# A change to a kernel

A Trainium2 kernel in raw Bass. Each change is traced through the code before it is run; then its result is given, and at the end why.

## The inputs

From the reference program:

~~~python
kernel_name = 'mk_conv_preact_d2_conv_nchw256_4965d5'
~~~

The reference program's inputs, by name, type and shape:

~~~text
x: float32 [8, 256, 56, 56]
L0_conv_dw_off_w: float32 [256, 1, 7, 7]
L0_conv_dw_off_b: float32 [256]
L0_conv_pw_off_w: float32 [18, 256, 1, 1]
L0_conv_pw_off_b: float32 [18]
L0_conv_dw_msk_w: float32 [256, 1, 7, 7]
L0_conv_dw_msk_b: float32 [256]
L0_conv_pw_msk_w: float32 [9, 256, 1, 1]
L0_conv_pw_msk_b: float32 [9]
L0_conv_weight: float32 [256, 256, 3, 3]
L0_conv_bias: float32 [256]
L1_conv_conv_w: float32 [256, 1024]
L1_conv_gamma: float32 [256]
L1_conv_beta: float32 [256]
~~~

## The kernel

This version passes the check below. Parts that the changes do not touch are left out, as marked.

~~~python
from contextlib import ExitStack
# ... lines 2 to 7 stand in the diff
ACT = mybir.ActivationFunctionType
B, C, H, W = 8, 256, 56, 56
P = 128
CH = C // P
HW = H * W
ROWS = 8
NG = H // ROWS
GP = ROWS * W
TROWS = 2
NT = ROWS // TROWS
TP = TROWS * W
K = 9
# ... lines 20 to 31 stand in the diff
SPLIT = 5 * NT
UH = H // 2
# ... lines 34 to 48 stand in the diff
    with ExitStack() as ctx:
        def sb(name, shape, dt=F32):
            return ctx.enter_context(nc.sbuf_tensor(name, shape, dt))
# ... lines 52 to 58 stand in the diff
        bias_s = sb("bias_s", [P, CH])
        gamma_s = sb("gamma_s", [P, CH])
        beta_s = sb("beta_s", [P, CH])
        ident = sb("ident", [P, P])
        sel = sb("sel", [P, NO])
# ... lines 64 to 72 stand in the diff
        clamped = sb("clamped", [TP, NT, 2 * K])
        cell_i = sb("cell_i", [TP, NT, 2 * K], I32)
# ... lines 75 to 87 left out
        slots_all = sb("slots", [P, SLOTS, 4, C])
        slots = slots_all[0:TP]
        comb = sb("comb", [TP, SBUFS, C])
# ... lines 91 to 99 stand in the diff
        ybuf = sb("ybuf", [P, 2, GP])
        st_y = sb("st_y", [P, CH, B * NG, 6])
        bn = sb("bn", [P, CH, 8])
        banks = [ctx.enter_context(nc.psum_tensor(f"bank{i}", [P, 512], F32)) for i in range(8)]
# ... lines 104 to 118 stand in the diff
        z_ready = sem("z_ready")
        z_copied = sem("z_copied")
        off_ready = sem("off_ready")
        front_dve = sem("front_dve")
        idx_ready = sem("idx_ready")
        idx_staged = sem("idx_staged")
        slot_claimed = sem("slot_claimed")
        sp_passed, dve_passed, pe_passed = sem("sp_passed"), sem("dve_passed"), sem("pe_passed")
# ... lines 127 to 131 left out
        combined = sem("combined")
        comb_read = sem("comb_read")
        samp_ready = sem("samp_ready")
        samp_copied = sem("samp_copied")
# ... lines 136 to 142 stand in the diff
        x1_normed = sem("x1_normed")
        x1_extended = sem("x1_extended")
        y_mm = sem("y_mm")
        y_chain = sem("y_chain")
        y_ready = sem("y_ready")
        rows_free = sem("rows_free")
        ybuf_free = sem("ybuf_free")
# ... lines 150 to 167 stand in the diff
            return n // NT, n % NT
# ... lines 169 to 186 stand in the diff
            last_front()
            second_image(B - 2)
# ... lines 189 to 196 left out
        def _(sp):
# ... lines 198 to 213 left out
            ):
                sp.dma_start(dst, src).then_inc(loaded, 16)
# ... lines 216 to 238 stand in the diff
                        sp.sem_inc(sp_passed, 1)
# ... lines 240 to 257 stand in the diff
                    sp.dma_start(x1_v[bass.ds(bb, 1), :, :, bass.ds(j * GP, GP)]
# ... lines 259 to 301 stand in the diff
                    return
                g = bb * NG + j
                ring = g % RING
                pool.wait_ge(idx_ready, g + 1 + PRIMED)
                def stage_indices(buf, n_staged):
                    nc.gpsimd.tensor_copy(buf[:].rearrange("p t k -> p (t k)"),
                                          idx_ring[:, bass.ds(ring, 1), :].rearrange("p a n -> p (a n)"))\
# ... lines 309 to 315 stand in the diff
                        stage_indices(idx_b, 2)
                    buf = idx_a if n < SPLIT else idx_b
                    pool.wait_ge(combined, after_combined(g, n - SLOTS))
                    pool.sem_inc(slot_claimed, 1)
                    pool.indirect_dma_start(
                        slots[:, n % SLOTS, :, :].rearrange("p s c -> p (s c)"), None,
                        tables[bp].rearrange("e s c -> e (s c)"),
                        bass.IndirectOffsetOnAxis(ap=buf[:, t, k:k + 1], axis=0),
                    ).then_inc(gathered[n % SLOTS], 16)
# ... lines 325 to 339 stand in the diff
            dve.sem_inc(combined, SLOTS)
            dve.wait_ge(setup_dve, 1)
            dve.wait_ge(loaded, N_LOADS * 16)
            for c in range(CH):
                for kx in range(KS):
                    for f, lo, hi in ((0, 0, 2 * K), (1, 2 * K, NO)):
                        n = hi - lo
                        taps = dw_tmp[:, f, c, :].rearrange("p (y x) -> p y x", x=KS)[:, :, kx:kx + 1]
# ... lines 348 to 355 stand in the diff
                                                   dwb_s[:, f, c:c + 1], None, ALU.add)
            last.then_inc(setup_dve, 1)
            src = [l1_tmp[:, i * CH * C:(i + 1) * CH * C].rearrange("p (m o) -> p m o", m=CH) for i in range(3)]
            sums = l1_tmp[:, 3 * CH * C:5 * CH * C].rearrange("p (a m o) -> p a m o", a=2, m=CH)
            scale = 0.5 / 16
# ... lines 361 to 368 left out
            for i, s in ((1, scale), (2, scale), (3, scale), (4, -scale)):
                last = nc.vector.tensor_scalar(w_l1[:, :, i, :], w_l1[:, :, i, :], s, None, ALU.mult)
            last.then_inc(setup_dve, 1)
            dve.wait_ge(setup_pe, 1)
            nc.vector.tensor_tensor(bias_row, off_ps[0:TP, 0:NO], pwb_tmp, ALU.add).then_inc(setup_dve, 1)
            dve.wait_ge(setup_dve, 6)
# ... lines 375 to 380 stand in the diff
                dve.sem_inc(dve_passed, 1)
                nc.vector.bn_aggr(q[:, 0:2], stats).then_inc(s["dve"], 1)
                dve.wait_ge(s["dve"], n * 5 + 1)
                nc.vector.scalar_tensor_tensor(q[:, 1:2], q[:, 0:1], q[:, 0:1], q[:, 1:2],
                                               ALU.mult, ALU.add).then_inc(s["dve"], 1)
                dve.wait_ge(s["pe"], n + 1)
                nc.vector.tensor_copy(q[:, 2:4], stat_ps[kind]).then_inc(s["dve"], 1)
                dve.wait_ge(s["dve"], n * 5 + 3)
                nc.vector.scalar_tensor_tensor(q[:, 6:7], q[:, 2:3], q[:, 2:3], q[:, 3:4],
                                               ALU.mult, ALU.subtract).then_inc(s["dve"], 1)
                dve.wait_ge(s["std"], n + 1)
                nc.vector.reciprocal(q[:, 4:5], q[:, 7:8]).then_inc(s["dve"], 1)
# ... lines 393 to 410 stand in the diff
                def after(i):
                    dve.wait_ge(front_dve, first + i)
                dve.wait_ge(off_ready, f + 1 + PRIMED)
                nc.vector.tensor_tensor(pos[:], off_ps[0:TP, 0:NT * NO].rearrange("p (t o) -> p t o", o=NO),
                                        base[:, bass.ds(j * NT, NT), :], ALU.add).then_inc(front_dve, 1)
# ... lines 416 to 427 left out
                nc.vector.tensor_tensor(frac[:], clamped[:], cell[:], ALU.subtract).then_inc(front_dve, 1)
                nc.vector.scalar_tensor_tensor(row_f[:], cell[:, :, 0:K], float(TS), cell[:, :, K:2 * K],
                                               ALU.mult, ALU.add).then_inc(front_dve, 1)
                after(8)
                nc.vector.tensor_scalar(frac0[:], frac[:], -1.0, 1.0, ALU.mult, ALU.add).then_inc(front_dve, 1)
# ... lines 433 to 439 stand in the diff
                nc.vector.tensor_tensor(my[:, 0], frac0[:, :, 0:K], pos[:, :, 2 * K:NO], ALU.mult)\
                    .then_inc(front_dve, 1)
                after(11)
                for cy in range(2):
                    for cx in range(2):
                        dst = wt_ring[:, bass.ds(ring, 1), 2 * cy + cx, :].rearrange("p a (t k) -> p (a t) k", t=NT)
                        last = nc.vector.tensor_tensor(dst, my[:, cy], (frac if cx else frac0)[:, :, K:2 * K],
# ... lines 447 to 468 left out
            def last_front():
                indices_and_weights(B * NG - 1, NG - 1)
            def step(fb, bb, lb, j, fp, bp, last=False):
# ... lines 472 to 477 stand in the diff
                            second_layer(lb, j, m)
                    return
# ... lines 480 to 485 stand in the diff
                        second_layer(lb, j, Y_AT.index(k - 1))
                if not last:
                    first_tap(g + 1)
                dve.wait_ge(tap_done, g * K + K + PRIMED)
                dve.wait_ge(xres_loaded, g * 16 + 16)
# ... lines 491 to 498 left out
            def second_layer(lb, j, m):
                done = lb * (CH * NG * 3) + j * (CH * 3) + 3 * m
# ... lines 501 to 503 left out
                for odd in range(2):
                    ins = nc.vector.scalar_tensor_tensor(
# ... lines 506 to 540 left out
            for m in range(CH):
                dve.wait_ge(bn_std, 4 * CH)
                nc.vector.tensor_tensor(bn[:, m, 5:6], bn[:, m, 0:1], bn[:, m, 4:5], ALU.mult).then_inc(bn_std, 1)
            for m in range(CH):
                dve.wait_ge(bn_std, 5 * CH)
# ... lines 546 to 556 stand in the diff
            def std(kind, n):
                s, q = norm[kind], nrm[kind]
# ... lines 559 to 574 stand in the diff
                    act.wait_ge(gathered[n % SLOTS], g * (GATHERS // SLOTS * 16) + 16 * (n // SLOTS + 1))
                    act.wait_ge(comb_read, g * GATHERS + (n + 1))
                    nc.scalar.mul(comb[:, n % SBUFS, :], slots[:, n % SLOTS, 0, :], wts0[:, t, k:k + 1])\
                        .then_inc(product, 1)
            def first_tap(g):
# ... lines 580 to 585 left out
                act.wait_ge(wts0_staged, g + 1)
# ... lines 587 to 604 stand in the diff
                    for i in range(ZS):
                        part = slice(32 * i, 32 * i + 32)
# ... lines 607 to 609 left out
                def copy_u():
                    act.wait_ge(u_ready, lb * (NG + 1) + (j + 2))
                    half_rows(bass.ds(j * UR + (1 + UR), UR))
                if lb is not None:
# ... lines 614 to 629 stand in the diff
                            act.wait_ge(samp_ready, g * K + (k + 1))
                        else:
                            act.wait_ge(comb_read, g * GATHERS + (SBUFS + NT * (k + 1)))
                        act.wait_ge(tap_done, g * K + k + PRIMED)
                        nc.scalar.copy(samp[:, c, :], samp_ps[c][:, 0:GP]).then_inc(samp_copied, 1)
                for k in range(K):
                    if k + 1 < K:
# ... lines 637 to 649 stand in the diff
                    nc.scalar.activation(x1img[:, m, cols], x1img[:, m, cols], ACT.Identity,
                                         bias=nrm[f"m{m}"][:, 5:6], scale=nrm[f"m{m}"][:, 4:5])\
                        .then_inc(x1_normed, 1)
# ... lines 653 to 657 left out
            def second_image(b):
# ... lines 659 to 668 left out
                act.wait_ge(y_ready, b * (CH * NG) + PRIMED)
                act.wait_ge(u_ready, b * (NG + 1) + 1)
# ... lines 671 to 677 stand in the diff
            act.wait_ge(bn_std, CH)
            for m in range(CH):
                nc.scalar.activation(bn[:, m, 2:3], bn[:, m, 1:2], ACT.Sqrt, bias=eps_s[:, 0:1], scale=1.0)\
# ... lines 681 to 690 stand in the diff
            pe.wait_ge(loaded, N_LOADS * 16)
            pe.wait_ge(setup_dve, 2)
            for f, lo, hi in ((0, 0, 2 * K), (1, 2 * K, NO)):
                for c in range(CH):
                    last = nc.tensor.matmul(off_ps[0:TP, lo:hi], dwb_wide[:, f, c, :], pw_s[:, c, lo:hi],
# ... lines 696 to 698 left out
            for primed in (rows_turned, off_ready, z_ready, tap_done):
                pe.sem_inc(primed, PRIMED)
            pe.wait_ge(setup_dve, SETUP_DVE)
            def stat(kind, n):
                s = norm[kind]
# ... lines 704 to 736 stand in the diff
                    for t in range(NT):
                        ins = nc.tensor.matmul(off_ps[0:TP, t * NO:(t + 1) * NO],
                                               z_s[:, t * TP:(t + 1) * TP], sel[:], start=True, stop=True)
                    ins.then_inc(off_ready, 1)
# ... lines 741 to 750 stand in the diff
                    if m == 0:
                        pe.wait_ge(y_ready, lb * (CH * NG) + j * CH + PRIMED)
                    else:
                        pe.wait_ge(y_ready, lb * (CH * NG) + j * CH + 1 + PRIMED)
                    for c in range(CH):
                        ins = nc.tensor.matmul(y_ps[:, 0:GP], w_l1[:, c, 0, m * P:(m + 1) * P],
# ... lines 757 to 769 left out
                def turn_samples(k):
                    for c in range(CH):
                        pe.wait_ge(samp_copied, g * (2 * K) + 2 * k + PRIMED)
                        for t in range(NT):
                            n = k * NT + t
                            pe.wait_ge(combined, after_combined(g, n))
                            ins = nc.tensor.transpose(samp_ps[c][:, t * TP:(t + 1) * TP],
# ... lines 777 to 781 left out
                def tap(k):
# ... lines 783 to 785 left out
                    for m in range(CH):
                        for c in range(CH):
                            ins = nc.tensor.matmul(out_ps[m][:, 0:GP], w_def[:, c, k, m * P:(m + 1) * P],
                                                   samp[:, c, :], start=(k == 0 and c == 0),
                                                   stop=(k == K - 1 and c == CH - 1))
                    ins.then_inc(tap_done, 1)
                for k in range(K):
# ... lines 793 to 807 stand in the diff
                    pe.wait_ge(u_copied, b * (4 * (NG + 1) + 1) + PRIMED)
                else:
                    pe.wait_ge(u_copied, b * (4 * (NG + 1) + 1) + piece * 4 + 1 + PRIMED)
                for m in range(CH):
                    for i in range(4 * CH):
                        q, c = i // CH, i % CH
                        pix = x1img[:, c, cols].rearrange("p (r a w d) -> p a d r w", a=2, d=2, w=UH)
                        ins = nc.tensor.matmul(off_ps[:, UCOL + m * UR * UH:UCOL + (m + 1) * UR * UH],
# ... lines 816 to 823 left out
def kernel(**inputs):
# ... lines 825 to 827 left out
    a = {k: np.asarray(v) for k, v in inputs.items()}
# ... lines 829 to 835 stand in the diff
        "dw": np.stack([a["L0_conv_dw_off_w"].reshape(C, KS * KS), a["L0_conv_dw_msk_w"].reshape(C, KS * KS)])
            .reshape(2, CH, P, KS * KS).transpose(2, 0, 1, 3),
# ... lines 838 to 864 left out
~~~

## The check

Each version is built for the chip and then run in the instruction-level simulator with its race detector on. The run must end, and the outputs must be finite and agree with the reference within bounds. A version can fail by a data race, a semaphore race, a deadlock, NaN or inf, wrong values, a read of memory that it has not written, or a refusal by the build. The simulator fills memory that was never written with NaN and refuses most reads of bytes that still belong to an earlier tile.

## Change 1, to the kernel above

~~~diff
--- before.py
+++ after.py
@@ -2,6 +2,7 @@
 import concourse.bass as bass
 from concourse import mybir
 F32 = mybir.dt.float32
+F32R = mybir.dt.float32r
 I32 = mybir.dt.int32
 U32 = mybir.dt.uint32
 ALU = mybir.AluOpType
@@ -20,12 +21,18 @@
 NO = 3 * K
 KS = 7
 PAD = KS // 2
-WP = W + 2 * PAD
 ZS = 4
-ZX = W + ZS - 1
+ZX = W + ZS
 ZW = ROWS * ZX
-TS = H + 2
-TE = -(-TS * TS // TP) * TP
+ABOVE = ROWS - PAD
+NP = (ABOVE + H + PAD) // ROWS
+WR = ROWS + 2 * PAD
+WC = W + 2 * PAD + 2
+TS = W + 2
+TR = NP * ROWS + 1
+TE = TR * TS
+WRITTEN = NP * 64
+ZEROS = 6
 GATHERS = K * NT
 SLOTS = 9
 SBUFS = 6
@@ -34,15 +41,16 @@
 UR = ROWS // 2
 UP = UH + 2
 UCOL = 128
-Y_AT = (4, 5)
+U_AT = 0
+Z_AT = K - KS
+Y_AT = (1, 3)
 RING = NG + 1
 EPS = 1e-5
 PRIMED = 1
-def build(nc, x, pw, pwb, dw, dwb, wdef, bias, wl1, gamma, beta, ident_in, sel_in, gavg_in, grid_in, out):
+def build(nc, x, xp, pw, pwb, dw, dwb, wdef, bias, wl1, gamma, beta, ident_in, sel_in, gavg_in, grid_in, out):
     tables = [nc.dram_tensor(f"table{i}", (TE, 4, C), F32, kind="Internal").ap() for i in range(2)]
     x1_d = nc.dram_tensor("x1_d", (B, C, HW), F32, kind="Internal").ap()
     y_d = nc.dram_tensor("y_d", (B, C, HW), F32, kind="Internal").ap()
-    x_v = x.rearrange("b (m p) h w -> b p m (h w)", p=P)
     x1_v = x1_d.rearrange("b (m p) n -> b p m n", p=P)
     y_v = y_d.rearrange("b (m p) n -> b p m n", p=P)
     out_v = out.rearrange("b (m p) h w -> b p m (h w)", p=P)
@@ -52,7 +60,8 @@
         def sem(name):
             return ctx.enter_context(nc.semaphore(name))
         w_def = sb("w_def", [P, CH, K, C])
-        w_z = sb("w_z", [P, CH, KS, 2, P])
+        w_zh = sb("w_zh", [P, CH, KS, 2, P], F32R)
+        w_zl = sb("w_zl", [P, CH, KS, 2, P], F32R)
         w_l1 = sb("w_l1", [P, CH, 5, C])
         pw_s = sb("pw_s", [P, CH, NO])
         dwb_s = sb("dwb_s", [P, 2, CH])
@@ -64,9 +73,14 @@
         gavg = sb("gavg", [P, P])
         base = sb("base", [TP, NG * NT, NO])
         eps_s = sb("eps_s", [P, 1])
-        raw = sb("raw", [P, HW])
-        xpad = sb("xpad", [P, CH, WP, ZX + ZS])
-        stage = sb("stage", [P, CH, ROWS, W])
+        raw = sb("raw", [P, CH, ROWS, W])
+        ahead = sb("ahead", [P, CH, GP])
+        keep = sb("keep", [P, NG])
+        edge_b = sb("edge_b", [P, CH, NG])
+        low_b = sb("low_b", [P, CH])
+        xn = sb("xn", [P, CH, ROWS, W])
+        win_h = sb("win_h", [P, CH, WR, WC], F32R)
+        win_l = sb("win_l", [P, CH, WR, WC], F32R)
         rows_t = sb("rows_t", [W, ROWS, C])
         z_s = sb("z_s", [P, GP])
         pos = sb("pos", [TP, NT, NO])
@@ -91,9 +105,10 @@
         samp = sb("samp", [P, CH, GP])
         xres = sb("xres", [P, CH, GP])
         x1img = sb("x1img", [P, CH, HW + GP])
-        st_n = sb("st_n", [P, NG, 6])
+        NORMS = ("n0", "n1", "m0", "m1")
+        st_n = sb("st_n", [P, CH, NG, 6])
         st_m = sb("st_m", [P, CH, NG, 6])
-        nrm = {k: sb(f"nrm_{k}", [P, 8]) for k in ("n", "m0", "m1")}
+        nrm = {k: sb(f"nrm_{k}", [P, 8]) for k in NORMS}
         upad = sb("upad", [P, CH, 1 + UR * (NG + 1), UP])
         vert = sb("vert", [P, ROWS, UP])
         resized = sb("resized", [P, ROWS, W])
@@ -104,15 +119,23 @@
         z_ps, out_ps, samp_ps, y_ps = banks[0], banks[2:4], banks[4:6], banks[1]
         off_ps, rows_ps = banks[6], banks[7]
         u_ps = off_ps[:, UCOL:UCOL + CH * UR * UH].rearrange("p (m r w) -> p m r w", m=CH, w=UH)
-        stat_ps = {"n": off_ps[:, 496:498], "m0": off_ps[:, 500:502], "m1": off_ps[:, 504:506]}
+        stat_ps = {k: off_ps[:, 496 + 4 * i:498 + 4 * i] for i, k in enumerate(NORMS)}
         loaded = sem("loaded")
         setup_dve = sem("setup_dve")
         setup_pe = sem("setup_pe")
         zero_src = sem("zero_src")
         zeroed = sem("zeroed")
         raw_loaded = sem("raw_loaded")
-        norm = {k: {s: sem(f"{k}_{s}") for s in ("dve", "pe", "std", "ready", "done")} for k in ("n", "m0", "m1")}
-        staged = sem("staged")
+        norm = {k: {s: sem(f"{k}_{s}") for s in ("dve", "pe", "std", "ready")} for k in NORMS}
+        edges_ready = sem("edges_ready")
+        img0_loaded = sem("img0_loaded")
+        ahead_loaded = sem("ahead_loaded")
+        ahead_read = sem("ahead_read")
+        shifted = sem("shifted")
+        low_ready = sem("low_ready")
+        xn_ready = sem("xn_ready")
+        high_ready = sem("high_ready")
+        rest_ready = sem("rest_ready")
         rows_turned = sem("rows_turned")
         rows_copied = sem("rows_copied")
         table_written = [sem(f"table_written{i}") for i in range(2)]
@@ -136,7 +159,6 @@
         tap_done = sem("tap_done")
         xres_loaded = sem("xres_loaded")
         x1_ready = sem("x1_ready")
-        x1_stats = sem("x1_stats")
         x1_stored = sem("x1_stored")
         u_ready = sem("u_ready")
         u_copied = sem("u_copied")
@@ -150,18 +172,26 @@
         y_stored = [sem(f"y_stored{i}") for i in range(2)]
         bn_chain = sem("bn_chain")
         bn_std = sem("bn_std")
-        in_y = [sem(f"in_y{m}") for m in range(CH)]
-        in_x1 = [sem(f"in_x1{m}") for m in range(CH)]
+        in_y = [sem(f"in_y{i}") for i in range(4)]
+        in_x1 = [sem(f"in_x1{i}") for i in range(4)]
         relu_done = sem("relu_done")
         sum_done = sem("sum_done")
-        out_stored = [sem(f"out_stored{m}") for m in range(CH)]
+        out_stored = [sem(f"out_stored{i}") for i in range(4)]
+        QP = HW // 2
+        def y_quarter(i):
+            return slots_flat[:, i * QP:(i + 1) * QP]
+        def x1_quarter(i):
+            return x1img[:, i // 2, i % 2 * QP:(i % 2 + 1) * QP]
         N_LOADS = 16
-        SETUP_DVE = 7
+        SETUP_DVE = 10
         l1_tmp = slots_all[:, 0:6, :, :].rearrange("p s a c -> p (s a c)")
-        zeros = slots_all[:, 6:9, :, :].rearrange("p s a c -> p (s a c)")
+        slots_flat = slots_all[:].rearrange("p s a c -> p (s a c)")
+        zeros = slots_flat[:, 5 * CH * C:5 * CH * C + C]
+        img0 = slots_flat[:, SLOTS * 4 * C - CH * HW:].rearrange("p (j m n) -> p j m n", j=NG, m=CH)
         dw_tmp = x1img[:, 0, 0:2 * CH * KS * KS].rearrange("p (f c k) -> p f c k", f=2, c=CH)
         pwb_tmp = x1img[0:TP, 0, 512:512 + NO]
-        grid_tmp = x1img[0:TP, 1, 0:NG * NT * NO].rearrange("p (t o) -> p t o", o=NO)
+        w_z = x1img[:, 1, 0:CH * KS * 2 * P].rearrange("p (c k h n) -> p c k h n", c=CH, k=KS, h=2)
+        grid_tmp = x1img[0:TP, 0, 2100:2100 + NG * NT * NO].rearrange("p (t o) -> p t o", o=NO)
         dwb_wide = x1img[:, 0, 1024:1024 + 2 * CH * TP].rearrange("p (f c n) -> p f c n", f=2, c=CH)
         bias_row = x1img[0:TP, 0, 2048:2048 + NO]
         def gather_no(n):
@@ -169,18 +199,18 @@
         def after_combined(g, n):
             return g * GATHERS + (SLOTS + n + 1)
         def schedule(eng, norm_image, second_image, step, first_tap=lambda g: None, last_front=lambda: None):
-            norm_image(0)
+            norm_image(0, 0)
             step(0, None, None, 0, 0, None)
             with eng.Fori(1, NG) as j:
                 step(0, None, None, j, 0, None)
-            norm_image(1)
+            norm_image(1, 1)
             first_tap(0)
             with eng.Fori(0, NG) as j:
                 step(1, 0, None, j, 1, 0)
             with eng.Fori(0, (B - 2) // 2) as pair:
                 for i in range(2):
                     b = pair * 2 + (i + 1)
-                    norm_image(b + 1)
+                    norm_image(b + 1, i)
                     second_image(b - 1)
                     with eng.Fori(0, NG) as j:
                         step(b + 1, b, b - 1, j, i, 1 - i)
@@ -216,23 +246,56 @@
             for i in range(3):
                 sp.dma_start(l1_tmp[:, i * CH * C:(i + 1) * CH * C].rearrange("p (m o) -> p m o", m=CH),
                              wl1[1 + i].rearrange("(m p) o -> p m o", p=P)).then_inc(loaded, 16)
+            sp.dma_start(img0, x[0:NG].rearrange("g p m n -> p g m n")).then_inc(img0_loaded, 16)
             sp.wait_ge(zero_src, 1)
             for table in tables:
-                sp.dma_start(table.rearrange("(p n) s c -> p n (s c)", p=TP),
-                             slots[:, SLOTS - 1:SLOTS].rearrange("p n s c -> p n (s c)")
-                             .broadcast_to((TP, TE // TP, 4 * C))).then_inc(zeroed, 16)
-            def norm_image(b):
-                for c in range(CH):
-                    sp.wait_ge(norm["n"]["done"], 2 * b + c + PRIMED)
-                    sp.dma_start(raw[:, :], x_v[bass.ds(b, 1), :, c, :].rearrange("b p n -> p (b n)"))\
-                        .then_inc(raw_loaded, 16)
+                rows = table.rearrange("(r e) s c -> r e s c", e=TS)
+                for dy in range(2):
+                    for dx in range(2):
+                        span = rows[1 - dy:TR - dy, :, 2 * dy + dx, :]
+                        span = span[:, TS - 2:TS, :] if dx else span[:, 0:TS:TS - 1, :]
+                        sp.dma_start(span, zeros[0:TR - 1, :].rearrange("p (a c) -> p a c", a=1)
+                                     .broadcast_to((TR - 1, 2, C))).then_inc(zeroed, 16)
+                    sp.dma_start(rows[dy * (TR - 1), :, 2 * dy:2 * dy + 2, :],
+                                 zeros[0:TS, :].rearrange("p (a c) -> p a c", a=1).broadcast_to((TS, 2, C)))\
+                        .then_inc(zeroed, 16)
+            def load_piece(n):
+                sp.wait_ge(xn_ready, n + PRIMED)
+                sp.sem_inc(sp_passed, 1)
+                sp.dma_start(raw[:].rearrange("p m r w -> p (m r w)"),
+                             xp[bass.ds(n % (B * NP), 1)].rearrange("a p n -> p (a n)")).then_inc(raw_loaded, 16)
+            def store_rows(fb, piece, fp):
+                n = fb * NP + piece
+                sp.wait_ge(rows_copied, n * 4 + 4 + PRIMED)
+                if not isinstance(fb, int):
+                    sp.wait_ge(combined, (fb - 1) * (NG * GATHERS) + SLOTS)
+                for dy in range(2):
+                    for dx in range(2):
+                        rows = tables[fp].rearrange("(r e) s c -> r e s c", e=TS)
+                        span = rows[bass.ds(piece * ROWS + (1 - dy), ROWS), 1 - dx:1 - dx + W, 2 * dy + dx, :]
+                        sp.dma_start(span.rearrange("r e c -> e r c"), rows_t[:])\
+                            .then_inc(table_written[fp], 16)
+            def rows_stored(fb, piece, fp):
+                sp.wait_ge(table_written[fp], fb // 2 * WRITTEN + (piece * 64 + 64))
+                sp.sem_inc(rows_free, 1)
+            def norm_image(b, fp):
+                load_piece(b * NP + 1)
+                store_rows(b, 0, fp)
+                rows_stored(b, 0, fp)
             def step(fb, bb, lb, j, fp, bp, last=False):
                 if bb is not None:
                     g = bb * NG + j
                     sp.wait_ge(x1_ready, g * 2 + PRIMED)
                     sp.sem_inc(sp_passed, 1)
-                    sp.dma_start(xres[:], x_v[bass.ds(bb, 1), :, :, bass.ds(j * GP, GP)]
-                                 .rearrange("b p m n -> p (b m) n")).then_inc(xres_loaded, 16)
+                    sp.dma_start(xres[:], x[bass.ds(g, 1)].rearrange("b p m n -> p (b m) n"))\
+                        .then_inc(xres_loaded, 16)
+                if fb is not None:
+                    f = fb * NG + j
+                    load_piece(fb * NP + j + 2)
+                    sp.wait_ge(ahead_read, f + PRIMED)
+                    sp.sem_inc(sp_passed, 1)
+                    sp.dma_start(ahead[:], x[bass.ds((f + NG) % (B * NG), 1)].rearrange("b p m n -> p (b m) n"))\
+                        .then_inc(ahead_loaded, 16)
                 if lb is not None:
                     for m in range(CH):
                         sp.wait_ge(y_ready, lb * (CH * NG) + j * CH + (m + 1) + PRIMED)
@@ -240,18 +303,7 @@
                         sp.dma_start(y_v[bass.ds(lb, 1), :, m, bass.ds(j * GP, GP)]
                                      .rearrange("b p n -> p (b n)"), ybuf[:, m, :]).then_inc(y_stored[m], 16)
                 if fb is not None:
-                    f = fb * NG + j
-                    first_two = isinstance(fb, int)
-                    sp.wait_ge(rows_copied, f * 4 + 4 + PRIMED)
-                    sp.wait_ge(zeroed, 2 * 16)
-                    if not first_two:
-                        sp.wait_ge(combined, (fb - 1) * (NG * GATHERS) + SLOTS)
-                    for dy in range(2):
-                        for dx in range(2):
-                            first = j * (ROWS * TS) + ((1 - dy) * TS + (1 - dx))
-                            span = tables[fp][bass.ds(first, ROWS * TS), 2 * dy + dx, :]
-                            sp.dma_start(span.rearrange("(r e) c -> e r c", e=TS)[0:W], rows_t[:])\
-                                .then_inc(table_written[fp], 16)
+                    store_rows(fb, j + 1, fp)
                 if bb is not None:
                     sp.wait_ge(x1_ready, g * 2 + 2 + PRIMED)
                     sp.sem_inc(sp_passed, 1)
@@ -259,43 +311,47 @@
                                  .rearrange("b p m n -> p (b m) n"),
                                  x1img[:, :, bass.ds(j * GP, GP)]).then_inc(x1_stored, 16)
                 if fb is not None:
-                    sp.wait_ge(table_written[fp], fb // 2 * (NG * 64) + (j * 64 + 64))
-                    sp.sem_inc(rows_free, 1)
+                    rows_stored(fb, j + 1, fp)
                 if lb is not None:
                     for m in range(CH):
                         sp.wait_ge(y_stored[m], lb * (NG * 16) + (j * 16 + 16))
                         sp.sem_inc(ybuf_free, 1)
             def second_image(b):
                 pass
+            load_piece(0)
             schedule(sp, norm_image, second_image, step)
             for i in range(2):
                 sp.wait_ge(y_stored[i], B * NG * 16)
             sp.wait_ge(x1_stored, B * NG * 16)
             sp.wait_ge(y_mm, B * CH * NG)
-            def load_half(b, m):
-                sp.dma_start(xpad[:, m].rearrange("p h w -> p (h w)")[:, 0:HW],
-                             y_v[bass.ds(b, 1), :, m, :].rearrange("b p n -> p (b n)")).then_inc(in_y[m], 16)
-                sp.dma_start(x1img[:, m, 0:HW],
-                             x1_v[bass.ds(b, 1), :, m, :].rearrange("b p n -> p (b n)")).then_inc(in_x1[m], 16)
-            def store_half(b, m):
-                sp.wait_ge(sum_done, b * CH + (m + 1))
-                sp.dma_start(out_v[bass.ds(b, 1), :, m, :].rearrange("b p n -> p (b n)"),
-                             x1img[:, m, 0:HW]).then_inc(out_stored[m], 16)
-            for m in range(CH):
-                load_half(0, m)
+            def load_quarter(b, i):
+                m, cols = i // 2, slice(i % 2 * QP, i % 2 * QP + QP)
+                sp.dma_start(y_quarter(i), y_v[bass.ds(b, 1), :, m, cols].rearrange("b p n -> p (b n)"))\
+                    .then_inc(in_y[i], 16)
+                sp.dma_start(x1_quarter(i), x1_v[bass.ds(b, 1), :, m, cols].rearrange("b p n -> p (b n)"))\
+                    .then_inc(in_x1[i], 16)
+            def store_quarter(b, i):
+                m, cols = i // 2, slice(i % 2 * QP, i % 2 * QP + QP)
+                sp.wait_ge(sum_done, b * 4 + (i + 1))
+                sp.dma_start(out_v[bass.ds(b, 1), :, m, cols].rearrange("b p n -> p (b n)"), x1_quarter(i))\
+                    .then_inc(out_stored[i], 16)
+            for i in range(4):
+                load_quarter(0, i)
             with sp.Fori(0, B - 1) as b:
-                for m in range(CH):
-                    store_half(b, m)
-                for m in range(CH):
-                    sp.wait_ge(out_stored[m], b * 16 + 16)
-                    load_half(b + 1, m)
-            for m in range(CH):
-                store_half(B - 1, m)
-            for m in range(CH):
-                sp.wait_ge(out_stored[m], B * 16)
+                for i in range(4):
+                    store_quarter(b, i)
+                    if i >= 1:
+                        sp.wait_ge(out_stored[i - 1], b * 16 + 16)
+                        load_quarter(b + 1, i - 1)
+                sp.wait_ge(out_stored[3], b * 16 + 16)
+                load_quarter(b + 1, 3)
+            for i in range(4):
+                store_quarter(B - 1, i)
+            for i in range(4):
+                sp.wait_ge(out_stored[i], B * 16)
         @block.gpsimd
         def _(pool):
-            def norm_image(b):
+            def norm_image(b, fp):
                 pass
             def step(fb, bb, lb, j, fp, bp, last=False):
                 if bb is None:
@@ -309,7 +365,7 @@
                         .then_inc(idx_staged, 1)
                     pool.wait_ge(idx_staged, g * 2 + n_staged)
                 stage_indices(idx_a, 1)
-                pool.wait_ge(table_written[bp], bb // 2 * (NG * 64) + NG * 64)
+                pool.wait_ge(table_written[bp], bb // 2 * WRITTEN + WRITTEN)
                 for n in range(GATHERS):
                     k, t = gather_no(n)
                     if n == SPLIT:
@@ -325,15 +381,18 @@
             def second_image(b):
                 pass
             pool.wait_ge(setup_dve, SETUP_DVE)
-            pool.wait_ge(zeroed, 2 * 16)
+            pool.wait_ge(zeroed, 2 * ZEROS * 16)
             schedule(pool, norm_image, second_image, step)
         @block.vector
         def _(dve):
-            for primed in (x1_ready, idx_ready, y_ready):
+            for primed in (x1_ready, idx_ready, y_ready, ahead_read, rest_ready):
                 dve.sem_inc(primed, PRIMED)
             nc.vector.memset(zeros, 0.0).then_inc(zero_src, 1)
-            nc.vector.memset(xpad[:].rearrange("p m h w -> p (m h w)"), 0.0)
-            nc.vector.memset(w_z[:].rearrange("p m k h n -> p (m k h n)"), 0.0)
+            for win in (win_h, win_l):
+                nc.vector.memset(win[:].bitcast(F32).rearrange("p m h w -> p (m h w)"), 0.0)
+            nc.vector.memset(w_z.rearrange("p m k h n -> p (m k h n)"), 0.0)
+            nc.vector.memset(keep[:, 0:NG - 1], 1.0)
+            nc.vector.memset(keep[:, NG - 1:NG], 0.0)
             nc.vector.memset(z_s[:], 0.0)
             nc.vector.memset(eps_s[:], EPS)
             nc.vector.memset(dwb_wide.rearrange("p f c n -> p (f c n)"), 0.0).then_inc(setup_dve, 1)
@@ -348,8 +407,6 @@
                         dst = w_z[:, c, :, kx // 4, 32 * (kx % 4) + lo:32 * (kx % 4) + hi]
                         nc.vector.tensor_tensor(dst, pw_s[:, c:c + 1, lo:hi].broadcast_to((P, KS, n)),
                                                 taps.broadcast_to((P, KS, n)), ALU.mult)
-                    if kx == KS - 1 and c == CH - 1:
-                        break
             for f in range(2):
                 for c in range(CH):
                     last = nc.vector.tensor_scalar(dwb_wide[:, f, c, :], dwb_wide[:, f, c, :],
@@ -375,6 +432,15 @@
             nc.vector.tensor_tensor(base[:], grid_tmp,
                                     bias_row.rearrange("p (a o) -> p a o", a=1).broadcast_to((TP, NG * NT, NO)),
                                     ALU.add).then_inc(setup_dve, 1)
+            dve.wait_ge(setup_dve, 7)
+            nc.vector.tensor_copy(w_zh[:], w_z).then_inc(setup_dve, 1)
+            dve.wait_ge(setup_dve, 8)
+            nc.vector.tensor_tensor(w_zl[:], w_z, w_zh[:].bitcast(F32), ALU.subtract).then_inc(setup_dve, 1)
+            dve.wait_ge(img0_loaded, 16)
+            for j in range(NG):
+                for m in range(CH):
+                    last = nc.vector.bn_stats(st_n[:, m, j, :], img0[:, j, m, :])
+            last.then_inc(setup_dve, 1)
             dve.wait_ge(setup_dve, SETUP_DVE)
             def norm_chain(kind, stats, n):
                 s, q = norm[kind], nrm[kind]
@@ -393,18 +459,27 @@
                 dve.wait_ge(s["dve"], n * 5 + 5)
                 nc.vector.tensor_scalar(q[:, 5:6], q[:, 2:3], q[:, 4:5], -1.0,
                                         ALU.mult, ALU.mult).then_inc(s["ready"], 1)
-            def norm_image(b):
-                for c in range(CH):
-                    dve.wait_ge(raw_loaded, b * 32 + 16 * (c + 1))
-                    for i in range(NG):
-                        last = nc.vector.bn_stats(st_n[:, i, :], raw[:, i * GP:(i + 1) * GP])
-                    last.then_inc(x1_stats, 1)
-                    dve.wait_ge(x1_stats, b * 2 + (c + 1))
-                    if c == 0:
-                        dve.wait_ge(norm["n"]["done"], 2 * b + PRIMED)
-                    else:
-                        dve.wait_ge(norm["n"]["done"], 2 * b + 1 + PRIMED)
-                    norm_chain("n", st_n[:].rearrange("p a b -> p (a b)"), b * 2 + c)
+            def norm_image(b, fp):
+                dve.wait_ge(ahead_read, b * NG + PRIMED)
+                dve.wait_ge(xn_ready, b * NP + PRIMED)
+                for m in range(CH):
+                    kind = f"n{m}"
+                    norm_chain(kind, st_n[:, m].rearrange("p a b -> p (a b)"), b)
+                    dve.wait_ge(norm[kind]["ready"], b + 1)
+                    nc.vector.tensor_scalar(edge_b[:, m, :], keep[:], nrm[kind][:, 5:6], None, ALU.mult)\
+                        .then_inc(edges_ready, 1)
+                split(b * NP)
+            def split(n):
+                dve.wait_ge(high_ready, n + 1 + PRIMED)
+                nc.vector.tensor_tensor(win_l[:, :, WR - ROWS:WR, PAD:PAD + W], xn[:],
+                                        win_h[:, :, WR - ROWS:WR, PAD:PAD + W].bitcast(F32), ALU.subtract)\
+                    .then_inc(rest_ready, 1)
+            def look_ahead(f, j):
+                dve.wait_ge(ahead_loaded, f * 16 + 16)
+                for m in range(CH):
+                    ins = nc.vector.bn_stats(st_n[:, m, bass.ds(j, 1), :].rearrange("p a b -> p (a b)"),
+                                             ahead[:, m, :])
+                ins.then_inc(ahead_read, 1)
             def indices_and_weights(f, j):
                 steps = 11
                 first = f * steps
@@ -433,7 +508,7 @@
                 ring = f % RING
                 nc.vector.tensor_scalar(
                     idx_ring[:, bass.ds(ring, 1), :].rearrange("p a (t k) -> p (a t) k", t=NT), row_f[:],
-                    float(TS + 1), None, ALU.add)
+                    float((ABOVE + 1) * TS + 1), None, ALU.add)
                 nc.vector.tensor_tensor(my[:, 1], frac[:, :, 0:K], pos[:, :, 2 * K:NO], ALU.mult)\
                     .then_inc(front_dve, 1)
                 after(9)
@@ -472,6 +547,9 @@
                 last_group = (j + (NG - 1)) % NG
                 if fb is not None and bb is None and not isinstance(j, int):
                     indices_and_weights(fb * NG + j - 1, last_group)
+                if fb is not None and bb is None:
+                    split(fb * NP + j + 1)
+                    look_ahead(fb * NG + j, j)
                 if bb is None:
                     if lb is not None:
                         for m in range(CH):
@@ -480,6 +558,10 @@
                 g = bb * NG + j
                 for k in range(1, K):
                     combine(g, k)
+                    if fb is not None and k == 1:
+                        split(fb * NP + j + 1)
+                    if fb is not None and k == 6:
+                        look_ahead(fb * NG + j, j)
                     if fb is not None and k == 4:
                         indices_and_weights(fb * NG + j - 1, last_group)
                     if lb is not None and k - 1 in Y_AT:
@@ -546,11 +628,10 @@
                 nc.vector.tensor_tensor(bn[:, m, 6:7], beta_s[:, m:m + 1], bn[:, m, 5:6], ALU.subtract)\
                     .then_inc(bn_std, 1)
             with dve.Fori(0, B) as b:
-                for m in range(CH):
-                    dve.wait_ge(relu_done, b * CH + (m + 1))
-                    dve.wait_ge(in_x1[m], b * 16 + 16)
-                    nc.vector.tensor_tensor(x1img[:, m, 0:HW], x1img[:, m, 0:HW],
-                                            xpad[:, m].rearrange("p h w -> p (h w)")[:, 0:HW], ALU.add)\
+                for i in range(4):
+                    dve.wait_ge(relu_done, b * 4 + (i + 1))
+                    dve.wait_ge(in_x1[i], b * 16 + 16)
+                    nc.vector.tensor_tensor(x1_quarter(i), x1_quarter(i), y_quarter(i), ALU.add)\
                         .then_inc(sum_done, 1)
         @block.scalar
         def _(act):
@@ -559,16 +640,53 @@
                 act.wait_ge(s["dve"], n * 5 + 4)
                 nc.scalar.activation(q[:, 7:8], q[:, 6:7], ACT.Sqrt, bias=eps_s[:, 0:1], scale=-1.0)\
                     .then_inc(s["std"], 1)
-            def norm_image(b):
-                for c in range(CH):
-                    n = b * 2 + c
-                    std("n", n)
-                    act.wait_ge(norm["n"]["ready"], n + 1)
+            def copy_rows(n, q):
+                act.wait_ge(rows_turned, n * 4 + (q + 1) + PRIMED)
+                if q == 0:
+                    act.wait_ge(rows_free, n + PRIMED)
+                nc.scalar.copy(rows_t[:, 2 * q:2 * q + 2, :],
+                               rows_ps[0:W, :].rearrange("p (r c) -> p r c", r=2)).then_inc(rows_copied, 1)
+            def take_piece(b, piece):
+                n = b * NP + piece
+                act.wait_ge(raw_loaded, n * 16 + 16)
+                act.wait_ge(rows_turned, n * 4 + PRIMED)
+                act.wait_ge(rest_ready, n + PRIMED)
+                for m in range(CH):
+                    scale, shift = nrm[f"n{m}"][:, 4:5], nrm[f"n{m}"][:, 5:6]
+                    if isinstance(piece, int):
+                        nc.scalar.copy(xn[:, m, 0:ABOVE, :], raw[:, m, 0:ABOVE, :])
+                        ins = nc.scalar.activation(xn[:, m, ABOVE:ROWS, :], raw[:, m, ABOVE:ROWS, :],
+                                                   ACT.Identity, bias=shift, scale=scale)
+                    else:
+                        if m == 0:
+                            act.wait_ge(xn_ready, n + PRIMED)
+                            nc.scalar.copy(low_b[:].rearrange("p (m a) -> p m a", a=1),
+                                           edge_b[:, :, bass.ds(piece - 1, 1)]).then_inc(low_ready, 1)
+                        nc.scalar.activation(xn[:, m, 0:ABOVE, :], raw[:, m, 0:ABOVE, :],
+                                             ACT.Identity, bias=shift, scale=scale)
+                        if m == 0:
+                            act.wait_ge(low_ready, b * NG + piece)
+                        ins = nc.scalar.activation(xn[:, m, ABOVE:ROWS, :], raw[:, m, ABOVE:ROWS, :],
+                                                   ACT.Identity, bias=low_b[:, m:m + 1], scale=scale)
+                ins.then_inc(xn_ready, 1)
+                if not isinstance(piece, int):
+                    act.wait_ge(z_ready, b * NG + (piece - 1) + PRIMED)
+                    act.wait_ge(high_ready, n + PRIMED)
+                    for win in (win_h, win_l):
+                        ins = nc.scalar.copy(win[:, :, 0:WR - ROWS, :], win[:, :, ROWS:WR, :].bitcast(F32))
+                    ins.then_inc(shifted, 1)
+                    act.wait_ge(shifted, b * NG + piece)
+                else:
                     act.wait_ge(z_ready, b * NG + PRIMED)
-                    nc.scalar.activation(xpad[:, c, PAD:PAD + H, PAD:PAD + W],
-                                         raw[:].rearrange("p (h w) -> p h w", w=W), ACT.Identity,
-                                         bias=nrm["n"][:, 5:6], scale=nrm["n"][:, 4:5])\
-                        .then_inc(norm["n"]["done"], 1)
+                act.wait_ge(xn_ready, n + 1 + PRIMED)
+                nc.scalar.copy(win_h[:, :, WR - ROWS:WR, PAD:PAD + W], xn[:]).then_inc(high_ready, 1)
+            def norm_image(b, fp):
+                for m in range(CH):
+                    std(f"n{m}", b)
+                act.wait_ge(edges_ready, b * CH + CH)
+                take_piece(b, 0)
+                for q in range(4):
+                    copy_rows(b * NP, q)
             def products(g, k):
                 for t in range(NT):
                     n = k * NT + t
@@ -587,18 +705,6 @@
                 products(g, 0)
             def step(fb, bb, lb, j, fp, bp, last=False):
                 f = None if fb is None else fb * NG + j
-                def stage_rows():
-                    act.wait_ge(norm["n"]["done"], fb * 2 + 2 + PRIMED)
-                    act.wait_ge(rows_turned, f * 4 + PRIMED)
-                    for c in range(CH):
-                        nc.scalar.copy(stage[:, c], xpad[:, c, bass.ds(j * ROWS + PAD, ROWS), PAD:PAD + W])\
-                            .then_inc(staged, 1)
-                def copy_rows(q):
-                    act.wait_ge(rows_turned, f * 4 + (q + 1) + PRIMED)
-                    if q == 0:
-                        act.wait_ge(rows_free, f + PRIMED)
-                    nc.scalar.copy(rows_t[:, 2 * q:2 * q + 2, :],
-                                   rows_ps[0:W, :].rearrange("p (r c) -> p r c", r=2)).then_inc(rows_copied, 1)
                 def copy_z():
                     act.wait_ge(z_ready, f + 1 + PRIMED)
                     act.wait_ge(off_ready, f + PRIMED)
@@ -614,16 +720,14 @@
                     normalise(lb, bass.ds(j * GP + GP, GP))
                 if bb is None:
                     if fb is not None:
-                        stage_rows()
+                        take_piece(fb, j + 1)
                         for q in range(4):
-                            copy_rows(q)
+                            copy_rows(fb * NP + j + 1, q)
                         copy_z()
                     if lb is not None:
                         copy_u()
                     return
                 g = bb * NG + j
-                if fb is not None:
-                    stage_rows()
                 def copy_samples(k):
                     for c in range(CH):
                         if c == 0:
@@ -637,13 +741,15 @@
                         products(g, k + 1)
                     elif not last:
                         first_tap(g + 1)
+                    if fb is not None and k == 0:
+                        take_piece(fb, j + 1)
                     copy_samples(k)
                     if fb is not None:
-                        if k < 4:
-                            copy_rows(k)
-                        if k == KS - 1:
+                        if Z_AT <= k < Z_AT + 4:
+                            copy_rows(fb * NP + j + 1, k - Z_AT)
+                        if k == Z_AT + KS - 1:
                             copy_z()
-                    if lb is not None and k == 2:
+                    if lb is not None and k == U_AT:
                         copy_u()
             def normalise(b, cols):
                 for m in range(CH):
@@ -671,7 +777,7 @@
                 half_rows(slice(1, 1 + UR))
                 act.wait_ge(u_copied, b * (4 * (NG + 1) + 1) + 4 + PRIMED)
                 nc.scalar.copy(upad[:, :, 0, :], upad[:, :, 1, :]).then_inc(u_copied, 1)
-            for primed in (norm["n"]["done"], x1_normed, u_copied, rows_copied, z_copied, samp_copied):
+            for primed in (xn_ready, high_ready, x1_normed, u_copied, rows_copied, z_copied, samp_copied):
                 act.sem_inc(primed, PRIMED)
             act.wait_ge(setup_dve, 1)
             schedule(act, norm_image, second_image, step, first_tap)
@@ -681,10 +787,10 @@
                     .then_inc(bn_std, 1)
             act.wait_ge(bn_std, 6 * CH)
             with act.Fori(0, B) as b:
-                for m in range(CH):
-                    act.wait_ge(in_y[m], b * 16 + 16)
-                    y = xpad[:, m].rearrange("p h w -> p (h w)")[:, 0:HW]
-                    nc.scalar.activation(y, y, ACT.Relu, bias=bn[:, m, 6:7], scale=bn[:, m, 4:5])\
+                for i in range(4):
+                    act.wait_ge(in_y[i], b * 16 + 16)
+                    nc.scalar.activation(y_quarter(i), y_quarter(i), ACT.Relu, bias=bn[:, i // 2, 6:7],
+                                         scale=bn[:, i // 2, 4:5])\
                         .then_inc(relu_done, 1)
         @block.tensor
         def _(pe):
@@ -704,33 +810,36 @@
                 pe.wait_ge(s["dve"], n * 5 + 2)
                 nc.tensor.matmul(stat_ps[kind], gavg[:], nrm[kind][:, 0:2], start=True, stop=True)\
                     .then_inc(s["pe"], 1)
-            def norm_image(b):
-                for c in range(CH):
-                    stat("n", b * 2 + c)
+            def turn_rows(n, q):
+                if q == 0:
+                    pe.wait_ge(xn_ready, n + 1 + PRIMED)
+                pe.wait_ge(rows_copied, n * 4 + q + PRIMED)
+                pe.sem_inc(pe_passed, 1)
+                for r in range(2):
+                    for c in range(CH):
+                        ins = nc.tensor.transpose(rows_ps[0:W, r * C + c * P:r * C + (c + 1) * P],
+                                                  xn[:, c, 2 * q + r, :], ident[:])
+                ins.then_inc(rows_turned, 1)
+            def norm_image(b, fp):
+                for m in range(CH):
+                    stat(f"n{m}", b)
+                for q in range(4):
+                    turn_rows(b * NP, q)
             def step(fb, bb, lb, j, fp, bp, last=False):
                 f = None if fb is None else fb * NG + j
                 def z_rows(ky):
                     if ky == 0:
-                        pe.wait_ge(norm["n"]["done"], fb * 2 + 2 + PRIMED)
+                        pe.wait_ge(rest_ready, fb * NP + j + 2 + PRIMED)
                         pe.wait_ge(z_copied, f * ZS + PRIMED)
                     for h in range(2):
                         for c in range(CH):
-                            rhs = xpad[:, c, bass.ds(j * ROWS + ky, ROWS), ZS * h:ZS * h + ZX]
-                            ins = nc.tensor.matmul(z_ps[:, 0:ZW], w_z[:, c, ky, h, :], rhs,
-                                                   start=(ky == 0 and h == 0 and c == 0),
-                                                   stop=(ky == KS - 1 and h == 1 and c == CH - 1))
+                            for i, (w, win) in enumerate(((w_zh, win_h), (w_zh, win_l), (w_zl, win_h))):
+                                ins = nc.tensor.matmul(z_ps[:, 0:ZW], w[:, c, ky, h, :],
+                                                       win[:, c, ky:ky + ROWS, ZS * h:ZS * h + ZX],
+                                                       start=(ky == 0 and h == 0 and c == 0 and i == 0),
+                                                       stop=(ky == KS - 1 and h == 1 and c == CH - 1 and i == 2))
                     if ky == KS - 1:
                         ins.then_inc(z_ready, 1)
-                def turn_rows(q):
-                    if q == 0:
-                        pe.wait_ge(staged, f * 2 + 2)
-                    pe.wait_ge(rows_copied, f * 4 + q + PRIMED)
-                    pe.sem_inc(pe_passed, 1)
-                    for r in range(2):
-                        for c in range(CH):
-                            ins = nc.tensor.transpose(rows_ps[0:W, r * C + c * P:r * C + (c + 1) * P],
-                                                      stage[:, c, 2 * q + r, :], ident[:])
-                    ins.then_inc(rows_turned, 1)
                 def offsets():
                     pe.wait_ge(z_copied, f * ZS + ZS + PRIMED)
                     pe.wait_ge(idx_ready, f + PRIMED)
@@ -741,10 +850,9 @@
                 def front(i):
                     if fb is None or i < 0:
                         return
-                    if i < KS:
-                        z_rows(i)
                     if i < 4:
-                        turn_rows(i)
+                        turn_rows(fb * NP + j + 1, i)
+                    z_rows(i)
                 def second_rows():
                     half_rows(lb, j + 1, bass.ds(j * GP + GP, GP))
                 def second_layer(m):
@@ -793,15 +901,15 @@
                     turn_samples(k)
                     if k >= 1:
                         tap(k - 1)
-                    front(k)
+                    front(k - Z_AT)
                     if lb is not None:
-                        if k == 2:
+                        if k == U_AT:
                             second_rows()
                         if k in Y_AT:
                             second_layer(Y_AT.index(k))
-                    if fb is not None and k == K - 1:
-                        offsets()
                 tap(K - 1)
+                if fb is not None:
+                    offsets()
             def half_rows(b, piece, cols):
                 pe.wait_ge(x1_normed, b * (2 * NG + 2) + piece * 2 + 2 + PRIMED)
                 if isinstance(piece, int):
@@ -829,7 +937,9 @@
     off_w = a["L0_conv_pw_off_w"].reshape(K, 2, C)
     off_b = a["L0_conv_pw_off_b"].reshape(K, 2)
     arrays = {
-        "x": a["x"],
+        "x": a["x"].reshape(B, CH, P, NG, GP).transpose(0, 3, 2, 1, 4).reshape(B * NG, P, CH, GP),
+        "xp": np.pad(a["x"], ((0, 0), (0, 0), (ABOVE, NP * ROWS - ABOVE - H), (0, 0)))
+            .reshape(B, CH, P, NP, GP).transpose(0, 3, 2, 1, 4).reshape(B * NP, P, CH * GP),
         "pw": np.concatenate([off_w[:, 0], off_w[:, 1], a["L0_conv_pw_msk_w"].reshape(K, C)]).T
             .reshape(CH, P, NO).transpose(1, 0, 2),
         "pwb": np.concatenate([off_b[:, 0], off_b[:, 1], a["L0_conv_pw_msk_b"]]),
~~~

### Trace

1. Hunks, in the diff's order.
- Constants: F32R, ZX = 60, ZW = 480, ABOVE = 5, NP = 64 // 8 = 8, WR = 14, WC = 64, TS = 58, TR = 65, TE = 3770, WRITTEN = 512, ZEROS = 6, new U_AT, Z_AT = 2, Y_AT.
- Tensors: w_zh, w_zl, win_h, win_l in F32R; small raw; ahead, keep, edge_b, low_b, xn; xpad and stage gone.
- Semaphores: four norm kinds; edges_ready, img0_loaded, ahead_loaded, ahead_read, shifted, low_ready, xn_ready, high_ready, rest_ready; done, staged and x1_stats gone.
- Aliases: zeros and img0 in slots, w_z in x1img half 1, grid_tmp at column 2100, quarters for the last phase.
- schedule: norm_image takes a parity.
- SP: border zeros, load_piece, store_rows, rows_stored, ahead loads, quarter tail.
- Pool: the WRITTEN and zeroed counts.
- DVE: w_z split, statistics from img0, edge biases, split, look_ahead.
- ACT: take_piece, copy_rows. PE: turn_rows from xn, three-product z matmuls, offsets moved.
- Host: x regrouped, xp padded.

2. Space. Per partition, added: the second weight tile 14336, ahead 3584, xn 3584, windows 2 x 2*14*64*4 = 14336. Removed: raw 8960, xpad 2*62*63*4 = 31248, stage 3584. The total shrinks by about 8 KB, so space is not at issue.

3. Do the aliases overlap? Slots hold 9216 floats. l1 temporaries end at 5*512 = 2560, zeros take 2560..2816, and img0 begins at 9216 - 6272 = 2944. In x1img, w_z needs 2*7*2*128 = 3584 columns, exactly HW + GP. In half 0, dwb_wide ends at 1472, bias_row at 2075, grid_tmp at 2856. All are disjoint.

4. Setup counts. base takes setup_dve to 7; `dve.wait_ge(setup_dve, 7)` precedes the w_zh copy (8), then w_zl (9), then the last bn_stats (10). SETUP_DVE = 10 matches. Gathers start only after that and after `zeroed` 2*6*16 = 192; each table issues 2*(2+1) = 6 DMAs, giving 192.

5. Border zeros are no longer waited for before rows are stored. Can they collide? With dx = 0, zeros hit columns 0 and 57 and stores hit 1..56; with dx = 1, zeros hit 56, 57 and stores 0..55. With dy = 0, the zero row is 0 and stores cover 1..64; with dy = 1, it is 64 and stores cover 0..63. The regions are disjoint, so there is no order to need.

6. F32R operands. The windows and weights are read by matmul as F32R. `nc.vector.tensor_copy(w_zh[:], w_z)`, the subtract into `w_zl[:]`, the ACT copies into `win_h` and the split into `win_l` all write with F32R outputs. The initial memsets write zeros through a bitcast. Output is 480 columns, under 512. Window columns reach 4 + 60 = 64 = WC. The Trainium skill does not say whether a builder objects to the bitcast memset; a small risk stays.

7. Image 0, piece 0. SP `load_piece(0)` needs xn_ready >= 1 (primed). DVE norm_image waits ahead_read >= 1 and xn_ready >= 1, both primed, and runs the chains; edges_ready becomes 2. ACT `take_piece(b, 0)` has raw_loaded 16, rows_turned 1, rest_ready 1. It copies the five padding rows, normalises three, and takes xn_ready to 2. z_ready is 1; high_ready becomes 2. DVE `split(0)` needs high_ready >= 2 and takes rest_ready to 2. PE turns four row pairs and ACT copies them. SP stores them and raises rows_free. The priming of rows_free lies in left-out lines; the earlier code waited on f + PRIMED in the same way.

8. Next call. `step(0, None, None, 0, 0, None)` passes the literal j = 0. ACT has bb None and fb = 0, so `take_piece(fb, j + 1)` gets piece = 1, a Python int. Which branch does that choose? The test is `if isinstance(piece, int):`, not whether piece is 0. So piece 1 takes the first-piece branch: `nc.scalar.copy(xn[:, m, 0:ABOVE, :], raw[:, m, 0:ABOVE, :])` leaves image rows 3..7 unnormalised. The second test, `if not isinstance(piece, int):`, skips the window shift. Neither low_ready nor shifted is incremented for piece 1.

9. Does piece 1 itself still complete? Waits: raw_loaded 32 (SP loaded piece 1 after xn_ready 2), rows_turned 5, rest_ready 2. xn_ready becomes 3, z_ready >= 1 holds, high_ready becomes 3. DVE `split(1)` needs 3 and takes rest_ready to 3; PE z_rows needs 0 + 0 + 2 + 1 = 3. SP loads piece 2 on xn_ready >= 3. Row 0..5 of the windows are memset zeros, so z is finite but wrong. Nothing stops here.

10. First loop trip: `with eng.Fori(1, NG) as j`, so piece = j + 1 = 2 is a register expression, not an int; DVE relies on the same distinction in `not isinstance(j, int)`. ACT enters the other branch. For m = 0 it waits xn_ready >= 2 + 1 = 3, met. It copies low_b and increments low_ready from 0 to 1. It runs one activation, then executes `act.wait_ge(low_ready, b * NG + piece)` with 0*7 + 2 = 2. low_ready stands at 1.

11. Could anything else raise low_ready? The only increment printed is the low_b copy in this function, ahead of this wait on the same engine. The name is new, so older left-out lines cannot hold it. The ACT queue cannot pass its own wait, so the value stays 1. The formula plainly counts pieces 1..7 of each image, and piece 1 was skipped. `shifted` has the same shortage: b*NG + piece = 2 against one increment, so it would stick next even if low_ready did not.

12. Who else stops? xn_ready stays 3, so SP halts in `load_piece(0 * 8 + 3)`, which needs 4. DVE halts in `split(2)`, needing high_ready 4. PE halts in turn_rows for piece 2, needing xn_ready 4. Pool waits for idx_ready or table_written. No engine can move.

13. Races before that point: raw is overwritten only after xn_ready; xn after rows_turned and rest_ready; win_l rows 6..13 are written after high_ready, itself after z_ready. The z matmuls read after rest_ready. For piece 1 the skipped block removes the shift's writes and also the waits on high_ready and shifted, but ACT's wait on rest_ready, which DVE raises after its own wait on high_ready, still orders its copy into win_h, so it opens no conflict. The unread tail quarters total 6272 of 9216 floats and are never reached.

14. Weighing. The wrong values of piece 1 come first in time, but they are finite and no output is compared before the run ends. The ACT wait for low_ready >= 2 against 1 is certain on every schedule, on the second step of the first image. A build objection to the F32R bitcasts is only possible. The forecast is a hang.

Verdict before the run: it deadlocks (chance of passing: 3 in 100).

### Result

The version deadlocked.

~~~text
DeadlockException: Deadlock detected!
simulate(): machine quiescent with 9 timeline(s) still parked — deadlock:
  Core 0: ACT waits for an instruction of its own.
  The program has branches, so an instruction said to be still to come may never run.
  Core 0: ACT is stuck at I-6035 (Activation, kernel.py:669): low_ready (Sem127) is 1 and must be >= 2. ACT I-6028 (TensorCopy, kernel.py:663) adds 1 on each pass of its loop, and ACT is stuck in that loop at I-6035; 3 more instructions would add to it.
  Core 0: DVE is stuck at I-2481 (TensorTensor, kernel.py:474): high_ready (Sem129) is 3 and must be >= 4. ACT I-6046 (TensorCopy, kernel.py:682) would add 1, but comes 7 instructions after I-6035, where ACT is stuck; 6 more instructions would add to it.
  Core 0: PE is stuck at I-11437 (FusedRegOps, just before kernel.py:820): xn_ready (Sem128) is 3 and must be >= 4. ACT I-6037 (Activation, kernel.py:669) would add 1, but comes 2 instructions after I-6035, where ACT is stuck; 6 more instructions would add to it.
  Core 0: PL is stuck at I-921 (RegisterAlu, just before kernel.py:376): table_written0 (Sem133) is 128 and must be >= 512. SP I-152 (DMACopy, kernel.py:276) would add 16, but comes 9 instructions after I-118, where SP is stuck; 11 more instructions would add t
~~~

## Trying a fix

Steps 8 and 10 found it: the message's low_ready at 1, needing 2, is piece 2's wait after piece 1 took the `isinstance(piece, int)` branch. high_ready 3, xn_ready 3 and table_written0 128 follow. The message is cut after PL. Both tests must single out piece 0.

~~~diff
--- before.py
+++ after.py
@@ -654,5 +654,5 @@
                 for m in range(CH):
                     scale, shift = nrm[f"n{m}"][:, 4:5], nrm[f"n{m}"][:, 5:6]
-                    if isinstance(piece, int):
+                    if isinstance(piece, int) and piece == 0:
                         nc.scalar.copy(xn[:, m, 0:ABOVE, :], raw[:, m, 0:ABOVE, :])
                         ins = nc.scalar.activation(xn[:, m, ABOVE:ROWS, :], raw[:, m, ABOVE:ROWS, :],
@@ -670,5 +670,5 @@
                                                    ACT.Identity, bias=low_b[:, m:m + 1], scale=scale)
                 ins.then_inc(xn_ready, 1)
-                if not isinstance(piece, int):
+                if not (isinstance(piece, int) and piece == 0):
                     act.wait_ge(z_ready, b * NG + (piece - 1) + PRIMED)
                     act.wait_ge(high_ready, n + PRIMED)
~~~

Piece 1 now raises low_ready and shifted to 1, its own waits ask for 1, and piece 2 asks for 2. Its primed waits on xn_ready 2, z_ready 1 and high_ready 2 are met. Rows 3 to 7 are normalised and the windows shift, so the values are cured too. No space is added. The remaining risk is a second fault in the loops never reached, such as a race or the split weights' accuracy. Chance of passing: 85 in 100.

The patched version passed the check.

The pass confirms that with both tests narrowed to piece 0 the run ends, with values in bounds and no race reported; the patched version was not run on a chip. The patch cures the fault: it adds no order beyond what the change set for later pieces, and gives up nothing of the change. The second edit lets `shifted` count piece 1 as well, but neither edit was tested alone, so neither is proven by itself.

## Why change 1 failed

The rule comes from the code: a wait whose count is computed from an index needs every increment that the formula counts. Here `b * NG + piece` counts one from each of pieces 1 to 7 of an image and none from piece 0. The type test stands for "first piece", yet `schedule` unrolls one step with a Python literal. Before the change ACT's `stage_rows` had no first-piece branch, so every group raised `staged` alike. A chip would hang too: by the code no other increment can meet the wait.

The trace in hindsight. The forecast was right. Step 8 decided it by putting the literal `j = 0` through `isinstance(piece, int)`; steps 10 and 11 gave the values 2 and 1 that the message prints.

Step 6 left the F32R bitcast memsets open. The build accepted them here and in the patched version, which keeps them. Step 7 leaned on left-out lines for the priming of `rows_free`; the run went past that point. Step 12 left Pool's wait as either of two, and the message names `table_written0`. The `shifted` shortage of step 11 was never reached in the failing run; the second edit removes it from the patched version.

To carry over. Where a helper tells a first trip from later ones by `isinstance(..., int)`, list every call that passes a Python literal, including unrolled first steps with `j + 1`, and count the increments each branch gives against waits computed from the index.
